# Normalisation of the next batch's query tokens moved from the Vector engine to the Scalar engine, with statistics, rstd and shift spread over the closing x1/FFN loop

A Trainium2 kernel in raw Bass, reviewed for correctness before it was run.

## The reference

~~~python
import numpy as np
import jax
import jax.numpy as jnp
def _softmax(x, axis=-1):
    return jax.nn.softmax(x, axis=axis)
def _gelu(x):
    return jax.nn.gelu(x, approximate=True)
def _silu(x):
    return jax.nn.silu(x)
def _sigmoid(x):
    return jax.nn.sigmoid(x)
def _layernorm(x, axis=-1, eps=1e-05):
    m = jnp.mean(x, axis=axis, keepdims=True)
    v = jnp.var(x, axis=axis, keepdims=True)
    return (x - m) / jnp.sqrt(v + eps)
def _scatter_add(tgt, idx, src, axis=0):
    return tgt.at[idx].add(src)
def _segment_sum(src, seg, n):
    return jax.ops.segment_sum(src, seg, n)
kernel_name = 'mk_xattn_ffn_d1_seqx_r2_d97cf2'
def setup_inputs(seed: int=0):
    np.random.seed(seed)
    _w = jnp.asarray
    def _rec_inputs():
        import jax
        import jax.numpy as jnp
        _rk = jax.random.key(seed)
        x = -0.0005207 + 1.001 * jax.random.normal(jax.random.fold_in(_rk, 1), (8, 1024, 512), jnp.float32)
        _lenS = 1024 - jax.random.randint(jax.random.fold_in(_rk, 7), (8,), 0, max(1, 1024 // 4) + 1, jnp.int32)
        _lenS2 = 2048 - jax.random.randint(jax.random.fold_in(_rk, 8), (8,), 0, max(1, 2048 // 4) + 1, jnp.int32)
        _ctx_1024P = jax.random.normal(jax.random.fold_in(_rk, 11), (8, 16, 512), jnp.float32)
        _ctx_1024c = jax.random.dirichlet(jax.random.fold_in(_rk, 511), 0.3 * jnp.ones((16,), jnp.float32), (8, 2048))
        _ctx_1024t = jnp.einsum('bsk,bkd->bsd', _ctx_1024c, _ctx_1024P)
        _ctx_1024t = _ctx_1024t * jax.lax.rsqrt(jnp.mean(jnp.square(_ctx_1024t)) + 1e-12) * 0.953939
        ctx_1024 = 2.81802e-05 + 1.00001 * (_ctx_1024t + 0.3 * jax.random.normal(jax.random.fold_in(_rk, 611), (8, 2048, 512), jnp.float32))
        _validS = jnp.arange(1024)[None, :] < _lenS[:, None]
        _validS2 = jnp.arange(2048)[None, :] < _lenS2[:, None]
        _causal = jnp.tril(jnp.ones((1024, 1024), dtype=bool))
        mask_BxS2_bf1 = jnp.ones((8, 2048), dtype=bool)
        return (x, ctx_1024, mask_BxS2_bf1)
    x, ctx_1024, mask_BxS2_bf1 = _rec_inputs()
    def _L0_xattn_setup():
        import jax, jax.numpy as jnp
        import numpy as np
        EMB = 512
        HEADS = 16
        HEAD_DIM = EMB // HEADS
        EPS = 1e-05
        def _layer_norm(x, gamma, beta):
            m = jnp.mean(x, axis=-1, keepdims=True)
            v = jnp.mean(jnp.square(x - m), axis=-1, keepdims=True)
            return (x - m) / jnp.sqrt(v + EPS) * gamma + beta
        key = jax.random.key(seed)
        ks = jax.random.split(key, 8)
        B, Tx, Tc = (2, 512, 4096)
        scale = 1.0 / np.sqrt(EMB)
        return {'x': jax.random.normal(ks[0], (B, Tx, EMB), dtype=jnp.float32), 'context': jax.random.normal(ks[1], (B, Tc, EMB), dtype=jnp.float32), 'context_mask': jnp.ones((B, Tc), dtype=bool), 'Wq': jax.random.normal(ks[2], (EMB, EMB), dtype=jnp.float32) * scale, 'Wk': jax.random.normal(ks[3], (EMB, EMB), dtype=jnp.float32) * scale, 'Wv': jax.random.normal(ks[4], (EMB, EMB), dtype=jnp.float32) * scale, 'Wo': jax.random.normal(ks[5], (EMB, EMB), dtype=jnp.float32) * scale, 'bo': jnp.zeros((EMB,), dtype=jnp.float32), 'g1': jnp.ones((EMB,), dtype=jnp.float32), 'b1': jnp.zeros((EMB,), dtype=jnp.float32), 'g2': jnp.ones((EMB,), dtype=jnp.float32), 'b2': jnp.zeros((EMB,), dtype=jnp.float32)}
    _L0_xattn_all = _L0_xattn_setup()
    _L0_xattn_in = {k: v for k, v in _L0_xattn_all.items() if k in ('Wq', 'Wk', 'Wv', 'Wo', 'bo', 'g1', 'b1', 'g2', 'b2')}
    del _L0_xattn_all
    def _L0_ffn_setup():
        import jax, jax.numpy as jnp
        import numpy as np
        BLOCK_SIZE = 32
        FP6_E2M3_MAX = 7.5
        def _build_fp6_e2m3_grid():
            vals = set()
            for bits in range(64):
                s = bits >> 5 & 1
                e = bits >> 3 & 3
                m = bits & 7
                v = m / 8.0 if e == 0 else (1.0 + m / 8.0) * 2.0 ** (e - 1)
                vals.add(-v if s else v)
            return np.array(sorted(vals), dtype=np.float32)
        _GRID = jnp.asarray(_build_fp6_e2m3_grid())
        def _nearest_on_grid(x, grid):
            idx = jnp.clip(jnp.searchsorted(grid, x), 0, grid.shape[0] - 1)
            idx_lo = jnp.maximum(idx - 1, 0)
            v_hi = grid[idx]
            v_lo = grid[idx_lo]
            return jnp.where(jnp.abs(x - v_lo) <= jnp.abs(x - v_hi), v_lo, v_hi)
        def _mx_quantize(t, eps=1e-30):
            rows, K = t.shape
            blocks = t.reshape(rows, K // BLOCK_SIZE, BLOCK_SIZE)
            scales = jnp.maximum(jnp.max(jnp.abs(blocks), axis=-1) / FP6_E2M3_MAX, eps)
            q = _nearest_on_grid(blocks / scales[..., None], _GRID)
            return (q, scales)
        key = jax.random.key(seed)
        k1, k2, k3 = jax.random.split(key, 3)
        x = jax.random.normal(k1, (8, 4096, 512), dtype=jnp.float32)
        weight = jax.random.normal(k2, (512, 512), dtype=jnp.float32) * 0.02
        bias = jax.random.normal(k3, (512,), dtype=jnp.float32) * 0.02
        return {'x': x, 'weight': weight, 'bias': bias}
    _L0_ffn_all = _L0_ffn_setup()
    _L0_ffn_in = {k: v for k, v in _L0_ffn_all.items() if k in ('weight', 'bias')}
    del _L0_ffn_all
    return {'x': x, 'ctx_1024': ctx_1024, 'mask_BxS2_bf1': mask_BxS2_bf1, 'L0_xattn_Wq': _L0_xattn_in['Wq'], 'L0_xattn_Wk': _L0_xattn_in['Wk'], 'L0_xattn_Wv': _L0_xattn_in['Wv'], 'L0_xattn_Wo': _L0_xattn_in['Wo'], 'L0_xattn_bo': _L0_xattn_in['bo'], 'L0_xattn_g1': _L0_xattn_in['g1'], 'L0_xattn_b1': _L0_xattn_in['b1'], 'L0_xattn_g2': _L0_xattn_in['g2'], 'L0_xattn_b2': _L0_xattn_in['b2'], 'L0_ffn_weight': _L0_ffn_in['weight'], 'L0_ffn_bias': _L0_ffn_in['bias']}
def reference(x, ctx_1024, mask_BxS2_bf1, L0_xattn_Wq, L0_xattn_Wk, L0_xattn_Wv, L0_xattn_Wo, L0_xattn_bo, L0_xattn_g1, L0_xattn_b1, L0_xattn_g2, L0_xattn_b2, L0_ffn_weight, L0_ffn_bias):
    import jax
    import jax.numpy as jnp
    def _L0_xattn_ref(x, context, context_mask, Wq, Wk, Wv, Wo, bo, g1, b1, g2, b2):
        import jax, jax.numpy as jnp
        import numpy as np
        EMB = 512
        HEADS = 16
        HEAD_DIM = EMB // HEADS
        EPS = 1e-05
        def _layer_norm(x, gamma, beta):
            m = jnp.mean(x, axis=-1, keepdims=True)
            v = jnp.mean(jnp.square(x - m), axis=-1, keepdims=True)
            return (x - m) / jnp.sqrt(v + EPS) * gamma + beta
        B, Tx, C = x.shape
        Tc = context.shape[1]
        xn = _layer_norm(x, g1, b1)
        cn = _layer_norm(context, g2, b2)
        q = (xn @ Wq.T).reshape(B, Tx, HEADS, HEAD_DIM)
        k = (cn @ Wk.T).reshape(B, Tc, HEADS, HEAD_DIM)
        v = (cn @ Wv.T).reshape(B, Tc, HEADS, HEAD_DIM)
        scores = jnp.einsum('bqhs,bkhs->bhqk', q, k) / np.sqrt(HEAD_DIM)
        scores = jnp.where(context_mask[:, None, None, :], scores, -jnp.inf)
        attn = jax.nn.softmax(scores, axis=-1)
        out = jnp.einsum('bhqk,bkhs->bqhs', attn, v).reshape(B, Tx, C)
        return out @ Wo.T + bo
    def _L0_ffn_ref(x, weight, bias):
        import jax, jax.numpy as jnp
        import numpy as np
        BLOCK_SIZE = 32
        FP6_E2M3_MAX = 7.5
        def _build_fp6_e2m3_grid():
            vals = set()
            for bits in range(64):
                s = bits >> 5 & 1
                e = bits >> 3 & 3
                m = bits & 7
                v = m / 8.0 if e == 0 else (1.0 + m / 8.0) * 2.0 ** (e - 1)
                vals.add(-v if s else v)
            return np.array(sorted(vals), dtype=np.float32)
        _GRID = jnp.asarray(_build_fp6_e2m3_grid())
        def _nearest_on_grid(x, grid):
            idx = jnp.clip(jnp.searchsorted(grid, x), 0, grid.shape[0] - 1)
            idx_lo = jnp.maximum(idx - 1, 0)
            v_hi = grid[idx]
            v_lo = grid[idx_lo]
            return jnp.where(jnp.abs(x - v_lo) <= jnp.abs(x - v_hi), v_lo, v_hi)
        def _mx_quantize(t, eps=1e-30):
            rows, K = t.shape
            blocks = t.reshape(rows, K // BLOCK_SIZE, BLOCK_SIZE)
            scales = jnp.maximum(jnp.max(jnp.abs(blocks), axis=-1) / FP6_E2M3_MAX, eps)
            q = _nearest_on_grid(blocks / scales[..., None], _GRID)
            return (q, scales)
        batch_shape = x.shape[:-1]
        in_features = x.shape[-1]
        x2 = x.astype(jnp.float32).reshape(-1, in_features)
        w2 = weight.astype(jnp.float32)
        xq, xs = _mx_quantize(x2)
        wq, ws = _mx_quantize(w2)
        xd = (xq * xs[..., None]).reshape(x2.shape)
        wd = (wq * ws[..., None]).reshape(w2.shape)
        out = xd @ wd.T + bias
        return out.reshape(*batch_shape, -1)
    x = x + _L0_xattn_ref(_layernorm(x, axis=-1), ctx_1024, mask_BxS2_bf1, L0_xattn_Wq, L0_xattn_Wk, L0_xattn_Wv, L0_xattn_Wo, L0_xattn_bo, L0_xattn_g1, L0_xattn_b1, L0_xattn_g2, L0_xattn_b2)
    x = x + _L0_ffn_ref(_layernorm(x, axis=-1), L0_ffn_weight, L0_ffn_bias)
    return x
_drawn_inputs = setup_inputs
def setup_inputs(seed=0):
    import zlib
    import numpy as np
    out = dict(_drawn_inputs(seed))
    spreads = {'L0_xattn_bo': (0.0, 0.1),
     'L0_xattn_g1': (1.0, 0.2),
     'L0_xattn_b1': (0.0, 0.452),
     'L0_xattn_g2': (1.0, 0.2),
     'L0_xattn_b2': (0.0, 0.1)}
    factors = {'L0_ffn_bias': 3.546}
    for name, (base, spread) in spreads.items():
        noise = np.random.default_rng([zlib.crc32(name.encode()), seed]).standard_normal(out[name].shape)
        drawn = base * np.exp(spread * noise) if base else spread * noise
        out[name] = jnp.asarray(drawn.astype(out[name].dtype))
    for name, factor in factors.items():
        out[name] = (out[name] * factor).astype(out[name].dtype)
    return out
~~~

## The kernel before

This version passed the check below.

Parts that the change does not touch are left out, as marked.

~~~python
from contextlib import ExitStack
import concourse.bass as bass
from concourse import mybir
F32, F16, F8, U8 = mybir.dt.float32, mybir.dt.float16, mybir.dt.float8e4, mybir.dt.uint8
ALU, ACT, AX = mybir.AluOpType, mybir.ActivationFunctionType, mybir.AxisListType
P = 128
def ds(start, n):
    return slice(start, start + n)
HALF = 512
EPS = 1e-5
MASK_K = MASK_Q = 60000.0
MAX_SCALE = 256.0
W_SCALE = 64.0
BLOCK = 32
FP6_MAX, SCALE_MIN = 7.5, 1e-30
FP8_STEP = 64.0
def apart(eng, mark):
    eng.sem_inc(mark, 1)
class Chain:
    def __init__(self, eng, sem, mark):
        self.eng, self.sem, self.mark, self.n = eng, sem, mark, 0
    def did(self, ins):
        ins.then_inc(self.sem, 1)
        self.n += 1
    def settle(self):
# ... lines 26 to 29 left out
def build(nc, x, ctx_in, mask, wqT, wkT, wvT, woT, bo, affine_in, w, wb, out):
    B, T, D = x.shape
    C = ctx_in.shape[1]
    H, HD = 16, D // 16
    CC = D // P
    G = H * HD // P
    J = P // HD
    assert (T, C, D, CC, G, J) == (1024, 2048, 512, 4, 4, 4)
    KT = C // P
    NU = 2 * G
    QT = HALF // P
    XCH, CCH = T // HALF, C // HALF
    NCH = XCH + CCH
    qk = lambda f: [("qk", f, i) for i in range(4)]
    vs = lambda f: [("v", f, i) for i in range(4)]
    FRONT = [p for f in range(NCH) for p in qk(f) + (vs(f) if XCH <= f < NCH - 2 else [])] + vs(NCH - 2) + vs(NCH - 1)
    PARTS = ((0, HD + 2, 2 * HD + 2), (2 * HD, 0, HD))
    MASK = (HD, 3 * HD)
    def piece(r, h):
        o, i = divmod(r, 4)
        return o // 2, 2 * (o % 2) + i // 2, 2 * h + i % 2
    HEAD = [(r, 0) for r in range(16)] + [(r, 1) for r in range(8, 16)]
    NHEAD = len(HEAD)
    DURING = dict(zip(FRONT[-16:], [3, 3, 3, 3] + [3, 3, 3, 3] + [0, 3, 3, 3] + [4, 4, 4, 3]))
    TURN_AFTER = FRONT[-2]
    CALLS_FIRST = XCH
    NEXT_AT = (2, 6)
    CALLS = CCH + T // P + len(NEXT_AT)
    def call_x1(b, i):
        return b * CALLS + CALLS_FIRST + CCH + i + 1 + (sum(a < i for a in NEXT_AT) if b + 1 < B else 0)
    call_next = lambda b, i: call_x1(b, i) + 1
    TURN_AT = 1
    NB = D // BLOCK
    SCALE = float(HD) ** -0.5
    TT = T // P
    split_dram = nc.dram_tensor("weights_split", [P, 3 * CC * D], F32, kind="Internal").ap()
    wd_dram = nc.dram_tensor("ffn_weights_quantised", [P, CC * D], F32, kind="Internal").ap()
    levels = nc.dram_tensor("levels", [2, HALF], F16, kind="Internal").ap()
    mask_dram = nc.dram_tensor("mask_rows", [B, C], F16, kind="Internal").ap()
    nc.disable_value_cache = True
    with ExitStack() as es:
        sb = lambda name, shape, dt: es.enter_context(nc.sbuf_tensor(name, shape, dt))
        sem = lambda name: es.enter_context(nc.semaphore(name))
        KA = sb("keys_stacked", [P, H * C], F16)
        QA = sb("queries_stacked", [P, NU * J * HALF], F16)
        V = sb("values", [P, KT * D], F32)
        WO, WD = (sb(f"w{n}T", [P, CC, D], F32) for n in "od")
        W3 = sb("wkT_wvT_wqT", [P, 3 * CC * D], F32)
        split = lambda t: t.bitcast(F16).rearrange("p (s c d) -> p s c d", s=2, c=CC)
        WK, WV, WQ = (split(W3[:, CC * D * i:CC * D * i + CC * D]) for i in range(3))
        R = sb("region", [P, 8192], F32)
        T4 = [split(R[:, 2048 * i:2048 * i + 2048]) for i in range(2)]
        XB = [t.rearrange("p (n d) -> p n d", n=4) for t in (R[:, 4096:6144], V[:, 12 * D:16 * D], V[:, 8 * D:12 * D])]
        chunk_tokens = lambda c: XB[(0, 1, 2, 0, 1, 0)[c]]
        PR = [R[:, 2048 * i:2048 * i + 2048] for i in range(4)]
        SUMS = [W3[:, J * HALF * i:J * HALF * (i + 1)] for i in range(3)] + \
            [sb("sums3", [P, J * HALF], F32)[:, :], WD[:, :, :].rearrange("p c d -> p (c d)")]
        KS = [t.bitcast(F16).rearrange("p (s g t) -> p s g t", s=2, g=G) for t in (R[:, 6144:8192], SUMS[3])]
        AO = QA[:, :].bitcast(F32)
        AO_UNIT = J * HALF // 2
        X1 = R[:, 0:4096].rearrange("p (i d) -> p i d", i=TT)
        XD = [V[:, D * i:D * i + D] for i in range(2)]
        XDT = [V[:, D * (2 + i):D * (3 + i)].rearrange("p (c t) -> p c t", c=CC) for i in range(2)]
        RL = sb("row_sums_inverse", [P, HALF], F32)
        TF = [RL[:, :], sb("tokens_full", [P, HALF], F32)[:, :]]
        TF_FIRST = [V[:, D * i:D * i + D] for i in (6, 7)]
        Y8 = [RL[:, P * i:P * i + P].bitcast(F8) for i in range(2)]
        bo_all, wb_all = V[:, 4 * D:5 * D], V[:, 5 * D:6 * D]
        ident = sb("ident", [P, P], F32)
        ones = sb("ones", [P, HD], F32)
        zeros = sb("zeros", [HD, P], F16)
        spare = sb("spare", [P, 4], F32)
        affine = sb("affine", [P, 4, CC], F32)
        stats = sb("stats", [P, 4, 6], F32)
        mv = sb("mean_var", [P, 4, 2], F32)
        ve = sb("var_eps", [P, 4], F32)
        rs = sb("rstd", [P, 4], F32)
        stats1 = sb("x1_stats", [P, 1, 6], F32)
        mv1, ve1, rs1, nb1 = (
            [sb(f"x1_{n}{i}", [P, w], F32) for i in range(2)]
            for n, w in (("mean_var", 2), ("var_eps", 1), ("rstd", 1), ("minus_mean_rstd", 1)))
        mhalf = sb("minus_half", [P, 4], F32)
        mpart = sb("max_parts", [P, 2, 2, 2, QT, 4], F32)
        nmax = sb("minus_max", [P, 2, J * QT], F32)
        mT = [sb(f"max_rows{i}", [J * QT, P], F16) for i in range(2)]
        amax, qscale, inv64 = (sb(n, [P, NB], F32) for n in ("amax", "qscale", "inv64"))
        scale64 = [sb(f"scale64_{i}", [P, NB], F32) for i in range(2)]
        PS = es.enter_context(nc.psum_tensor("banks", [P, 8, HALF], F32))
        MXB = [PS[:, 0:2, :], PS[:, 2:4, :]]
        bank = lambda c: PS[:, c, :]
        OB, LB = bank(6), bank(7)
        PJB = [OB, LB]
        LEAD = 4
        out_bank = lambda i: bank((0, 1, 6, 7)[i % LEAD])
        TURN = PS[0:J * QT, 4, 0:P]
        def score_bank(tile, j):
            if tile < 8:
                return bank(4 + j % 2), 2
            slot = 4 * (tile - 8) + j + ((tile, j) >= (10, 2))
            return bank((7, 4, 5)[slot % 3]), 2 if tile == 10 and j >= 2 else 3
        def buffers(n):
            return [(0, 1, 2, 3, 4), (3, 1, 0, 2, 4), (2, 1, 3, 0, 4)][n % 3]
# ... lines 132 to 137 left out
        s_fl = sem("ffn_weights_loaded")
        s_tf = sem("full_tokens_copied")
        s_tl = sem("tokens_low_part")
        s_wr = sem("projection_weights_loaded")
        s_id = sem("ident_steps")
        s_cst = sem("constants_set")
        s_msk = sem("mask_steps")
        s_mdr = sem("mask_rows_stored")
        s_mk = sem("mask_row_loaded")
        s_x = [sem(f"tokens_loaded{i}") for i in range(3)]
        s_ve = sem("variance_ready")
        s_rs = sem("rstd_ready")
        s_nx = sem("tokens_normalised")
        s_tp = sem("transposed")
        s_te = sem("transposed_copied")
        s_pj = sem("projected")
        s_k1 = sem("high_part_written")
        s_k2 = sem("low_part_written")
        s_vv = sem("values_written")
        s_kd = [[sem(f"stacked_rows_stored{i}_{h}") for h in range(2)] for i in range(2)]
        s_mxf = sem("max_scores_made")
        s_mxd = sem("max_scores_reduced")
        s_nm = sem("maxima_ready")
        s_mt = sem("maxima_transposed")
        s_mc = sem("maxima_copied")
# ... lines 163 to 192 left out
        def _(e):
            x_chunks = lambda b: x[ds(b, 1)].rearrange("a (c n p) d -> p (a c) n d", p=P, n=4)
            def tokens(c, src):
                e.dma_start(chunk_tokens(c), src).then_inc(s_x[c % 3], 16)
            for i, src in enumerate((wkT, wvT, wqT)):
                e.dma_start(W3[:, CC * D * i:CC * D * i + CC * D].rearrange("p (c d) -> p c d", c=CC),
# ... lines 199 to 228 left out
            for b in range(0, B):
                xb = x_chunks(b)
                def context_tokens(c, turned):
                    e.wait_ge(s_tp, b * (CC * NCH) + CC * (turned + 1))
                    tokens(c, context_chunks(b)[:, c - XCH])
                def stack(c):
                    parts = (0, 0, 1) if c >= XCH else (0, 1, 0)
                    for h in range(2):
                        gs = slice(2 * h, 2 * h + 2)
                        e.wait_ge(s_k2, (b * NCH + c) * G + 2 * h + 2)
                        for i, part in enumerate(parts):
                            for j in range(J):
# ... lines 241 to 290 left out
            for c in range(3):
                e.wait_ge(s_x[c], B * NCH // 3 * 16)
            e.wait_ge(s_wr, B * 16)
        @blk.gpsimd
        def _(e):
# ... lines 296 to 302 left out
            for i, (s, n) in enumerate(((s_oc, 1), (s_on, 1), (s_an, 1), (s_out[1], 16))):
                e.memset(spare[:, i:i + 1], 0.0).then_inc(s, n)
            e.memset(mhalf[:, :], -0.5).then_inc(s_pr, 2)
            e.wait_ge(s_pr, 2)
            e.memset(QA[0:1, 0:HALF], MAX_SCALE).then_inc(s_cst, 1)
            e.memset(QA[0:1, HALF:2 * HALF], MASK_Q).then_inc(s_cst, 1)
            e.wait_ge(s_cst, 2)
            e.wait_ge(s_w, 16 * 4)
            e.tensor_copy(R[0:B, 2048:2048 + C], R[0:B, 0:C // 4].bitcast(U8)).then_inc(s_msk, 1)
            e.wait_ge(s_msk, 1)
            e.tensor_scalar(R[0:B, 1024:1024 + C // 2].bitcast(F16), R[0:B, 2048:2048 + C], MASK_K, -MASK_K,
                            ALU.mult, ALU.add).then_inc(s_msk, 1)
            def rstd(count, var=ve, out=rs):
                e.wait_ge(s_ve, count)
                e.tensor_tensor(out[:, :], var[:, :], mhalf[:, 0:var.shape[1]], ALU.pow).then_inc(s_rs, 1)
            for c in range(CALLS_FIRST):
                rstd(c + 1)
            e.wait_ge(s_mdr, 32)
            for b in range(0, B):
                def low_tokens(b, c, full, call=None):
                    for cc in range(CC):
                        e.wait_ge(s_te, b * (CC * NCH) + (CC * c + cc + 1))
                        e.tensor_tensor(T4[c % 2][:, 1, cc, :], full[cc % 2], T4[c % 2][:, 0, cc, :],
                                        ALU.subtract).then_inc(s_tl, 1)
                        if cc == 0 and call:
                            rstd(call)
                if b == 0:
                    low_tokens(0, 0, TF_FIRST)
                for c in range(1, NCH):
                    low_tokens(b, c, TF, b * CALLS + (CALLS_FIRST + c + 2 - XCH) if c + 1 < NCH else None)
                for g in range(0, G):
                    for q in range(2):
                        n = b * NU + 2 * g + q
                        def pair(p, dst, halfway=None):
                            i = 2 * (p % 2)
                            for h in range(2):
                                half = ds(2 * HALF * h, 2 * HALF)
                                e.wait_ge(s_ex, n * (KT * J) + (2 * p + 1) * J + 2 * h + 4)
                                e.tensor_tensor(SUMS[dst][:, half], PR[i][:, half], PR[i + 1][:, half],
                                                ALU.add).then_inc(s_pr, 1)
                                if h == 0 and halfway:
                                    halfway()
                        first, one, two, three, second = buffers(2 * g + q)
                        end = g == G - 1 and q == 1
                        late = b * (2 * NU - 2) + 2 * (2 * g + q)
                        def merge(i, p, src):
                            e.wait_ge(s_pr, n * 14 + 2 + 2 * (p + 1))
                            if i > 0:
                                e.wait_ge(s_acc, (3 * n + i) * 16)
                            e.dma_start(SUMS[first], SUMS[src], accum_op=ALU.add).then_inc(s_acc, 16)
                        def merge_late(p, src):
                            e.wait_ge(s_pr, n * 14 + 2 + 2 * (p + 1))
# ... lines 355 to 361 left out
                        if n > 0:
                            e.wait_ge(s_acc, 3 * n * 16)
                        pair(0, first, merge_last if g + q > 0 else None)
                        pair(1, one)
                        merge(0, 1, one)
                        if 2 <= 2 * g + q < NU - 1:
                            e.wait_ge(s_inv, n - 1)
                            ao = AO[:, ds((2 * g + q - 2) * AO_UNIT, HALF)]
                            e.tensor_tensor(ao, ao, RL[:, :], ALU.mult).then_inc(s_an, 1)
                        e.wait_ge(s_pv, n * KT + 4 + 3)
                        pair(2, two)
# ... lines 373 to 393 left out
                def x1_rstd(i):
                    var, out, shift = ve1[i % 2], rs1[i % 2], nb1[i % 2]
                    e.wait_ge(s_ve, call_x1(b, i))
                    if i >= 2:
                        e.wait_ge(s_nz, b * TT + i - 1)
                    e.tensor_tensor(out[:, :], var[:, :], mhalf[:, 0:1], ALU.pow).then_inc(s_rn, 1)
                    e.wait_ge(s_rn, b * TT + i + 1)
                    e.tensor_scalar(shift[:, :], mv1[i % 2][:, 0:1], out[:, :], -1.0,
                                    ALU.mult, ALU.mult).then_inc(s_rs, 1)
                def full_size(i):
                    e.wait_ge(s_qd, b * TT + i + 1)
                    e.tensor_tensor(XD[i % 2].rearrange("p (k e) -> p k e", e=BLOCK),
                                    Y8[i % 2].rearrange("p (k e) -> p k e", e=BLOCK),
                                    scale64[i % 2][:, :].rearrange("p (k o) -> p k o", o=1)
                                    .broadcast_to([P, NB, BLOCK]), ALU.mult).then_inc(s_xd, 1)
                out_bias(0)
                out_bias(1)
                for i in range(TT + 1):
                    if i > 0:
                        full_size(i - 1)
                    if i < TT:
                        x1_rstd(i)
                    if i > 0:
                        e.tensor_tensor(X1[:, i - 1, :], X1[:, i - 1, :], wb_all, ALU.add).then_inc(s_fb, 1)
                    if i + 2 < TT:
                        out_bias(i + 2)
                    if i in NEXT_AT and b + 1 < B:
                        rstd(call_next(b, i))
                if b + 1 < B:
                    low_tokens(b + 1, 0, TF_FIRST)
        @blk.vector
        def _(e):
            ch = Chain(e, s_dve, s_aparts[2])
            sums_turned = TF[1].rearrange("p (k e) -> p k e", e=HD)
            def norm_stats(tiles, stats, mean_var, var, twice=False):
                for i, t in enumerate(tiles):
                    ch.did(e.bn_stats(stats[:, i, :], t))
                    if i == 1:
                        yield
                ch.settle_apart()
                for i in range(len(tiles)):
                    ch.did(e.bn_aggr(mean_var[:, i, :], stats[:, i, :]))
                ch.settle()
                if twice:
                    e.tensor_scalar(var, mean_var[:, :, 1], 1 + EPS, EPS * EPS, ALU.mult, ALU.add).then_inc(s_ve, 1)
                else:
                    e.tensor_scalar(var, mean_var[:, :, 1], EPS, None, ALU.add).then_inc(s_ve, 1)
            def centre(dst, src, mean, rstd):
                return e.tensor_scalar(dst, src, mean, rstd, ALU.subtract, ALU.mult)
            def norm(c, b, call):
                tiles = [chunk_tokens(c)[:, i, :] for i in range(4)]
                twice = c < XCH
                e.wait_ge(s_x[c % 3], b * (NCH // 3 * 16) + c // 3 * 16 + 16)
                yield from norm_stats(tiles, stats, mv, ve[:, :], twice)
                yield
                e.wait_ge(s_rs, call)
                for i in range(4):
                    ins = centre(tiles[i], tiles[i], mv[:, i, 0:1], rs[:, i:i + 1])
                    if i == 1:
                        yield
                ins.then_inc(s_nx, 1)
            def fp6_small(t, y8, scale):
                tb = t.rearrange("p (k e) -> p k e", e=BLOCK)
                yb = y8.rearrange("p (k e) -> p k e", e=BLOCK)
                ch.did(e.tensor_reduce(amax[:, :], tb, AX.X, ALU.max, apply_absolute_value=True))
                ch.settle()
                ch.did(e.tensor_scalar(qscale[:, :], amax[:, :], 1.0 / FP6_MAX, SCALE_MIN, ALU.mult, ALU.max))
                ch.settle()
                ch.did(e.reciprocal(inv64[:, :], qscale[:, :]))
                ch.did(e.tensor_scalar(scale[:, :], qscale[:, :], FP8_STEP, None, ALU.mult))
                ch.settle()
                ch.did(e.tensor_scalar(inv64[:, :], inv64[:, :], 1.0 / FP8_STEP, None, ALU.mult))
                ch.settle_apart()
                return e.tensor_tensor(yb, tb, inv64[:, :].rearrange("p (k o) -> p k o", o=1)
                                       .broadcast_to([P, NB, BLOCK]), ALU.mult, saturate=False)
            def fp6(t):
                ch.did(fp6_small(t, Y8[0], scale64[0]))
                ch.settle_apart()
                tb, yb = (v.rearrange("p (k e) -> p k e", e=BLOCK) for v in (t, Y8[0]))
                return e.tensor_tensor(tb, yb, scale64[0][:, :].rearrange("p (k o) -> p k o", o=1)
                                       .broadcast_to([P, NB, BLOCK]), ALU.mult)
            e.wait_ge(s_wf, 48)
            for i in range(3):
                e.wait_ge(s_wh, i + 1)
                vi = split(V[:, CC * D * i:CC * D * (i + 1)])
                e.scalar_tensor_tensor(vi[:, 1, :, :].rearrange("p c d -> p (c d)"), W3[:, CC * D * i:CC * D * (i + 1)],
                                       W_SCALE, vi[:, 0, :, :].rearrange("p c d -> p (c d)"),
                                       ALU.mult, ALU.subtract).then_inc(s_wl, 1)
            e.wait_ge(s_w, 16 * 4)
            for n in range(4):
                fp6(XB[0][:, n, :]).then_inc(s_xd, 1)
            def queries_tokens(b, calls):
                yield from norm(0, b, calls[0])
                yield
# ... lines 488 to 490 left out
            for b in range(B):
                def low_part(f, i):
                    j = FRONT.index(("qk", f, i))
                    e.wait_ge(s_k1, b * (NCH * G) + G * f + i + 1)
                    e.scalar_tensor_tensor(KS[f % 2][:, 1, i, :], PJB[j % 2], 1.0 / W_SCALE, KS[f % 2][:, 0, i, :],
                                           ALU.mult, ALU.subtract).then_inc(s_k2, 1)
                NH = 2 * J * QT * NU
                def reduce_half(idx, parity, buf, r, h):
# ... lines 499 to 507 left out
                def unit(g, q, last):
# ... lines 509 to 520 left out
                    def normalise(m, n):
                        e.wait_ge(s_inv, m + 1)
                        ao = AO[:, ds(n * AO_UNIT, HALF)]
                        e.tensor_tensor(ao, ao, RL[:, :], ALU.mult).then_inc(s_an, 1)
                    end = last and q == 1
                    if not end:
# ... lines 527 to 549 left out
                for j, (p, f, i) in enumerate(FRONT):
                    if j > 0 and FRONT[j - 1][0] == "qk":
                        low_part(*FRONT[j - 1][1:])
                    if p == "qk" and i == 0:
                        parts = iter(())
                        if f + 2 < NCH:
                            parts = norm(f + 2, b, b * CALLS + (CALLS_FIRST + f + 3 - XCH))
                    if p == "qk":
                        next(parts, None)
                    for _ in range(DURING.get((p, f, i), 0)):
                        r, u = HEAD[done % NHEAD]
                        reduce_half(done, done % 2, u, r, done // NHEAD)
                        done += 1
                        if done == NHEAD + 16:
                            maxima(0, 0, NHEAD + 16)
                for t in range(QT):
                    max_row(2 * NHEAD + 2 * t, 1, t)
                for g in range(0, G - 1):
                    unit(g, 0, False)
                    unit(g, 1, False)
                unit(G - 1, 0, True)
                unit(G - 1, 1, True)
                parts = queries_tokens(b + 1, [call_next(b, i) for i in NEXT_AT]) if b + 1 < B else iter(())
                def x1_tile(i):
                    e.wait_ge(s_op, b * TT + i + 1)
                    e.wait_ge(s_xb, b * TT + i + 1)
                    e.tensor_tensor(X1[:, i, :], out_bank(i), X1[:, i, :], ALU.add).then_inc(s_x1, 1)
                    e.wait_ge(s_x1, b * TT + i + 1)
                    if i >= 2:
                        e.wait_ge(s_rs, call_x1(b, i - 2))
                        e.wait_ge(s_nz, b * TT + i - 1)
                    for _ in norm_stats([X1[:, i, :]], stats1, mv1[i % 2][:, :].rearrange("p (i s) -> p i s", i=1),
                                        ve1[i % 2][:, :]):
                        pass
                def quantise(i):
                    e.wait_ge(s_nz, b * TT + i + 1)
                    if i >= 2:
                        e.wait_ge(s_xd, 4 + b * TT + i - 1)
                    fp6_small(XD[i % 2], Y8[i % 2], scale64[i % 2]).then_inc(s_qd, 1)
                def y_tile(i):
                    e.wait_ge(s_ff, b * TT + i + 1)
                    e.wait_ge(s_fb, b * TT + i + 1)
                    e.tensor_tensor(X1[:, i, :], bank(4 + i % 2), X1[:, i, :], ALU.add).then_inc(s_y, 1)
                for i in range(TT + 3):
                    if 1 <= i <= TT:
                        quantise(i - 1)
                    if i < TT:
                        x1_tile(i)
                    if i >= 3:
                        y_tile(i - 3)
                    if i >= 1:
                        next(parts, None)
        @blk.scalar
        def _(e):
            e.wait_ge(s_wf, 48)
            for i in range(3):
                vi = split(V[:, CC * D * i:CC * D * (i + 1)])
                e.activation(vi[:, 0, :, :].rearrange("p c d -> p (c d)"), W3[:, CC * D * i:CC * D * (i + 1)],
                             ACT.Copy, scale=W_SCALE).then_inc(s_wh, 1)
            for n in range(4):
                e.wait_ge(s_tt, n + 1)
                e.activation(WD[:, :, n * P:n * P + P], PS[:, n % 2, :].rearrange("p (c t) -> p c t", c=CC),
                             ACT.Copy).then_inc(s_tc, 1)
            e.wait_ge(s_mdr, 32)
            for b in range(0, B):
                def turned(b, c, buf, x_side, ccs=range(CC), full=TF, first_bank=4):
                    for cc in ccs:
                        k = CC * c + cc
                        e.wait_ge(s_tp, b * (CC * NCH) + k + 1)
                        if k >= 2:
                            e.wait_ge(s_tl, b * (CC * NCH) + k - 1)
                        for dst, done in ((full[cc % 2], s_tf), (T4[buf][:, 0, cc, :], s_te)):
                            e.activation(dst, bank(first_bank + cc % 2), ACT.Identity,
                                         bias=affine[:, 2 * x_side + 1, cc:cc + 1],
                                         scale=affine[:, 2 * x_side, cc:cc + 1]).then_inc(done, 1)
                def high_part(f, i, j):
                    if f > 1 and i % 2 == 0:
                        e.wait_ge(s_kd[f % 2][i // 2], (b * NCH // 2 + f // 2) * (16 * 3 * J))
                    e.wait_ge(s_pj, b * len(FRONT) + j + 1)
                    e.activation(KS[f % 2][:, 0, i, :], PJB[j % 2], ACT.Copy, scale=1.0 / W_SCALE).then_inc(s_k1, 1)
                def value(f, i, j):
                    e.wait_ge(s_pj, b * len(FRONT) + j + 1)
                    e.activation(V[:, ds((4 * (f - XCH) + i) * D, D)], PJB[j % 2], ACT.Copy,
                                 scale=1.0 / W_SCALE).then_inc(s_vv, 1)
                def exps(m, g, k, u, halfway=None):
                    kt = 4 * k + u
                    e.wait_ge(s_pv, m * KT + kt + (2 if kt in (2, 3) else 1))
                    for j in range(J):
                        if j % 2 == 0 and kt >= 4 and kt % 2 == 0:
# ... lines 639 to 642 left out
                        e.activation(PR[u % 4][:, j * HALF:j * HALF + HALF], score_bank(kt, j)[0], ACT.Exp,
                                     scale=SCALE).then_inc(s_ex, 1)
                        if j == 1 and halfway:
                            halfway()
                def turned_maxima(n, buf):
                    e.wait_ge(s_mt, b * NU + n + 1)
                    e.activation(mT[buf][:, :], TURN, ACT.Copy, scale=1.0 / MAX_SCALE).then_inc(s_mc, 1)
                def unit(g, q, last):
                    n = 2 * g + q
# ... lines 652 to 675 left out
                    if not end:
                        exps(m + 1, ng, 0, 0, outputs)
                    else:
                        outputs()
                        row_sums(m, KT)
                if b == 0:
                    turned(0, 0, 0, 1, range(CC), TF_FIRST, 6)
                for j, (p, f, i) in enumerate(FRONT):
                    if p == "qk":
                        high_part(f, i, j)
                        if 0 <= i + 1 - TURN_AT < 2 and f + 1 < NCH:
                            if f == 0 and i + 1 == TURN_AT:
                                e.wait_ge(s_out[1], b * 64 + 16)
                            turned(b, f + 1, (f + 1) % 2, int(f + 1 < XCH), range(CC // 2 * (i + 1 - TURN_AT), CC // 2 * (i + 2 - TURN_AT)))
                    else:
                        value(f, i, j)
                    if (p, f, i) == TURN_AFTER:
# ... lines 693 to 699 left out
                for i in range(TT + 2):
                    if i >= 2:
                        k = i - 2
                        e.wait_ge(s_tt, 4 + b * TT + k + 1)
                        if k >= 2:
                            e.wait_ge(s_ff, b * TT + k - 1)
                        e.activation(XDT[k % 2], bank(2 + k % 2).rearrange("p (c t) -> p c t", c=CC),
                                     ACT.Copy).then_inc(s_tc, 1)
                    if i < TT:
                        e.wait_ge(s_rs, call_x1(b, i))
                        e.activation(XD[i % 2], X1[:, i, :], ACT.Identity, bias=nb1[i % 2][:, :],
                                     scale=rs1[i % 2][:, :]).then_inc(s_nz, 1)
                    if i == TT:
                        e.wait_ge(s_out[0], b * 64 + 64)
                    if i >= TT and b + 1 < B:
                        turned(b + 1, 0, 0, 1, range(2 * (i - TT), 2 * (i - TT) + 2), TF_FIRST, 6)
                apart(e, s_aparts[1])
        @blk.tensor
        def _(e):
            def turn(dst, src):
                for i in range(4):
                    mm = e.transpose(dst[:, i * P:i * P + P], src(i), ident[:, :])
                return mm
            e.wait_ge(s_id, 2)
            for n in range(4):
                e.wait_ge(s_xd, n + 1)
                if n >= 2:
                    e.wait_ge(s_tc, n - 1)
                turn(bank(n % 2), lambda c: XB[0][:, n, c * P:c * P + P]).then_inc(s_tt, 1)
            e.wait_ge(s_tc, 4)
            e.wait_ge(s_w, 16 * 4)
            for b in range(0, B):
                def turn_chunk(b, c, first_bank=4):
                    e.wait_ge(s_nx, b * NCH + c + 1)
                    if c == 1 and b > 0:
                        e.wait_ge(s_y, b * TT)
                    for cc in range(CC):
                        k = CC * c + cc
                        if k >= 2:
                            e.wait_ge(s_te, b * (CC * NCH) + k - 1)
                        turn(bank(first_bank + cc % 2), lambda i: chunk_tokens(c)[:, i, cc * P:cc * P + P]).then_inc(s_tp, 1)
                        yield
                def contract(bank, lhs, rhs):
                    for cc in range(CC):
                        mm = e.matmul(bank, lhs(cc), rhs(cc), start=(cc == 0), stop=(cc == CC - 1))
                    return mm
                def contract_split(bank, lhs, rhs, beside, turning):
                    for cc in range(CC):
                        for i, (p, r) in enumerate(((0, 0), (0, 1), (1, 0))):
                            mm = e.matmul(bank, lhs(p, cc), rhs(r, cc), start=(cc == 0 and i == 0),
                                          stop=(cc == CC - 1 and i == 2))
                        next(beside, None)
                        if cc % 2 == 0:
                            next(turning, None)
                    return mm
                def front():
# ... lines 756 to 759 left out
                    done = 0
                    def head(first, n):
                        for d in range(first, first + n):
                            if d in (0, NHEAD):
                                c = XCH + CCH // 2 if d == 0 else NCH
                                for parity in range(2):
                                    e.wait_ge(s_kd[parity][0], (b * NCH // 2 + c // 2) * (16 * 3 * J))
                            if d == 0:
                                e.wait_ge(s_mk, 16 * H + b * 64 + 64)
# ... lines 769 to 772 left out
                    for j, (p, f, i) in enumerate(FRONT):
                        if p == "qk" and i == 0:
                            e.wait_ge(s_tl, b * (CC * NCH) + CC * (f + 1))
                        if j >= 2:
                            p2, f2, i2 = FRONT[j - 2]
                            if p2 == "qk":
                                e.wait_ge(s_k2, b * (NCH * G) + G * f2 + i2 + 1)
                            else:
                                e.wait_ge(s_vv, b * KT + 4 * (f2 - XCH) + i2 + 1)
                        tok = T4[f % 2]
                        if p == "qk" and i == TURN_AT and f + 1 < NCH:
# ... lines 784 to 787 left out
                        if p == "qk":
                            W = WK if f >= XCH else WQ
                            contract_split(PJB[j % 2], lambda s, cc: W[:, s, cc, i * P:i * P + P],
                                           lambda s, cc: tok[:, s, cc, :], beside, turning).then_inc(s_pj, 1)
                        else:
                            contract_split(PJB[j % 2], lambda s, cc: tok[:, s, cc, i * P:i * P + P],
                                           lambda s, cc: WV[:, s, cc, :], beside, turning).then_inc(s_pj, 1)
                        if (p, f, i) == TURN_AFTER:
                            turn_maxima(b * NU, 0)
                NH = 2 * J * QT * NU
                STR = 3 * HD + 2
# ... lines 799 to 806 left out
                def turn_maxima(m, buf):
                    e.wait_ge(s_nm, m + 1)
                    e.matmul(TURN, nmax[:, buf, :], ident[:, :], start=True, stop=True).then_inc(s_mt, 1)
                def step(m, ex, ka, qa, v, u, tile, row=None, after=None, sums=(), end=False, between=None, scores=True,
                         weigh=True, fresh=None, closing=False, turning=True):
                    if row:
# ... lines 813 to 912 left out
                for parity in range(2):
                    e.wait_ge(s_kd[parity][1], (b + 1) * NCH // 2 * (16 * 3 * J))
                e.wait_ge(s_mr, 64 * (b * NU) + 64)
                e.wait_ge(s_vv, b * KT + KT)
# ... lines 917 to 922 left out
                def out_project(i):
# ... lines 924 to 931 left out
                    contract(out_bank(i), lambda cc: AO[:, ds((2 * cc + i // 4) * AO_UNIT + i % 4 * P, P)],
                             lambda cc: WO[:, cc, :]).then_inc(s_op, 1)
                def turn_quantised(k):
                    e.wait_ge(s_xd, 4 + b * TT + k + 1)
                    if k >= 2:
                        e.wait_ge(s_tc, 4 + b * TT + k - 1)
                    turn(bank(2 + k % 2), lambda c: XD[k % 2][:, c * P:c * P + P]).then_inc(s_tt, 1)
                def ffn(k):
                    e.wait_ge(s_tc, 4 + b * TT + k + 1)
# ... lines 941 to 944 left out
                    contract(bank(4 + k % 2), lambda cc: XDT[k % 2][:, cc, :],
                             lambda cc: WD[:, cc, :]).then_inc(s_ff, 1)
                first_turns = turn_chunk(b + 1, 0, 6) if b + 1 < B else iter(())
                for i in range(LEAD):
# ... lines 949 to 966 left out
def kernel(x, ctx_1024, mask_BxS2_bf1, L0_xattn_Wq, L0_xattn_Wk, L0_xattn_Wv, L0_xattn_Wo, L0_xattn_bo,
# ... lines 968 to 981 left out
    aps = [nc.dram_tensor(f"in_{k}", a.shape, mybir.dt.from_np(a.dtype), kind="ExternalInput").ap()
           for k, a in ins.items()]
    y = nc.dram_tensor("out", ins["x"].shape, F32, kind="ExternalOutput").ap()
# ... lines 985 to 988 left out
~~~

## The change

The closing loop of each batch already computes the token statistics for the next batch's two query chunks. This version takes the centring pass off the Vector engine. GpSimd makes the rstd and minus-mean-times-rstd per token, and the Scalar engine applies them in place with one `Identity` activation per tile. The second chunk moves to the end of the loop (`NEXT_AT = (2, T // P - 1)`), and `token_stats` waits for the preceding rstd call so that the shared `stats`, `mv` and `ve` tiles can be reused.

~~~diff
--- before.py
+++ after.py
@@ -52,9 +52,9 @@
     NHEAD = len(HEAD)
     DURING = dict(zip(FRONT[-16:], [3, 3, 3, 3] + [3, 3, 3, 3] + [0, 3, 3, 3] + [4, 4, 4, 3]))
     TURN_AFTER = FRONT[-2]
     CALLS_FIRST = XCH
-    NEXT_AT = (2, 6)
+    NEXT_AT = (2, T // P - 1)
     CALLS = CCH + T // P + len(NEXT_AT)
     def call_x1(b, i):
         return b * CALLS + CALLS_FIRST + CCH + i + 1 + (sum(a < i for a in NEXT_AT) if b + 1 < B else 0)
     call_next = lambda b, i: call_x1(b, i) + 1
@@ -107,8 +107,9 @@
         stats1 = sb("x1_stats", [P, 1, 6], F32)
         mv1, ve1, rs1, nb1 = (
             [sb(f"x1_{n}{i}", [P, w], F32) for i in range(2)]
             for n, w in (("mean_var", 2), ("var_eps", 1), ("rstd", 1), ("minus_mean_rstd", 1)))
+        nb = sb("minus_mean_rstd", [P, 4], F32)
         mhalf = sb("minus_half", [P, 4], F32)
         mpart = sb("max_parts", [P, 2, 2, 2, QT, 4], F32)
         nmax = sb("minus_max", [P, 2, J * QT], F32)
         mT = [sb(f"max_rows{i}", [J * QT, P], F16) for i in range(2)]
@@ -146,8 +147,9 @@
         s_mk = sem("mask_row_loaded")
         s_x = [sem(f"tokens_loaded{i}") for i in range(3)]
         s_ve = sem("variance_ready")
         s_rs = sem("rstd_ready")
+        s_nr = sem("next_rstd_made")
         s_nx = sem("tokens_normalised")
         s_tp = sem("transposed")
         s_te = sem("transposed_copied")
         s_pj = sem("projected")
@@ -318,15 +320,25 @@
             for c in range(CALLS_FIRST):
                 rstd(c + 1)
             e.wait_ge(s_mdr, 32)
             for b in range(0, B):
-                def low_tokens(b, c, full, call=None):
+                def next_rstd(c):
+                    e.wait_ge(s_ve, call_next(b, NEXT_AT[c]))
+                    e.wait_ge(s_nx, (b + 1) * NCH + c)
+                    e.tensor_tensor(rs[:, :], ve[:, :], mhalf[:, :], ALU.pow).then_inc(s_nr, 1)
+                    e.wait_ge(s_nr, 2 * (b * XCH + c) + 1)
+                    e.tensor_tensor(nb[:, :], mv[:, :, 0], rs[:, :], ALU.mult).then_inc(s_nr, 1)
+                    e.wait_ge(s_nr, 2 * (b * XCH + c) + 2)
+                    e.tensor_scalar(nb[:, :], nb[:, :], -1.0, None, ALU.mult).then_inc(s_rs, 1)
+                def low_tokens(b, c, full, call=None, halfway=None):
                     for cc in range(CC):
                         e.wait_ge(s_te, b * (CC * NCH) + (CC * c + cc + 1))
                         e.tensor_tensor(T4[c % 2][:, 1, cc, :], full[cc % 2], T4[c % 2][:, 0, cc, :],
                                         ALU.subtract).then_inc(s_tl, 1)
                         if cc == 0 and call:
                             rstd(call)
+                        if cc == 1 and halfway:
+                            halfway()
                 if b == 0:
                     low_tokens(0, 0, TF_FIRST)
                 for c in range(1, NCH):
                     low_tokens(b, c, TF, b * CALLS + (CALLS_FIRST + c + 2 - XCH) if c + 1 < NCH else None)
@@ -416,12 +428,12 @@
                     if i > 0:
                         e.tensor_tensor(X1[:, i - 1, :], X1[:, i - 1, :], wb_all, ALU.add).then_inc(s_fb, 1)
                     if i + 2 < TT:
                         out_bias(i + 2)
-                    if i in NEXT_AT and b + 1 < B:
-                        rstd(call_next(b, i))
+                    if i == NEXT_AT[0] and b + 1 < B:
+                        next_rstd(0)
                 if b + 1 < B:
-                    low_tokens(b + 1, 0, TF_FIRST)
+                    low_tokens(b + 1, 0, TF_FIRST, halfway=lambda: next_rstd(1))
         @blk.vector
         def _(e):
             ch = Chain(e, s_dve, s_aparts[2])
             sums_turned = TF[1].rearrange("p (k e) -> p k e", e=HD)
@@ -439,13 +451,17 @@
                 else:
                     e.tensor_scalar(var, mean_var[:, :, 1], EPS, None, ALU.add).then_inc(s_ve, 1)
             def centre(dst, src, mean, rstd):
                 return e.tensor_scalar(dst, src, mean, rstd, ALU.subtract, ALU.mult)
+            def token_stats(c, b, call):
+                e.wait_ge(s_x[c % 3], b * (NCH // 3 * 16) + c // 3 * 16 + 16)
+                if call > 1:
+                    e.wait_ge(s_rs, call - 1)
+                yield from norm_stats([chunk_tokens(c)[:, i, :] for i in range(4)], stats, mv, ve[:, :], c < XCH)
             def norm(c, b, call):
                 tiles = [chunk_tokens(c)[:, i, :] for i in range(4)]
                 twice = c < XCH
-                e.wait_ge(s_x[c % 3], b * (NCH // 3 * 16) + c // 3 * 16 + 16)
-                yield from norm_stats(tiles, stats, mv, ve[:, :], twice)
+                yield from token_stats(c, b, call)
                 yield
                 e.wait_ge(s_rs, call)
                 for i in range(4):
                     ins = centre(tiles[i], tiles[i], mv[:, i, 0:1], rs[:, i:i + 1])
@@ -568,9 +584,9 @@
                     unit(g, 0, False)
                     unit(g, 1, False)
                 unit(G - 1, 0, True)
                 unit(G - 1, 1, True)
-                parts = queries_tokens(b + 1, [call_next(b, i) for i in NEXT_AT]) if b + 1 < B else iter(())
+                parts = [token_stats(c, b + 1, call_next(b, NEXT_AT[c])) if b + 1 < B else iter(()) for c in range(XCH)]
                 def x1_tile(i):
                     e.wait_ge(s_op, b * TT + i + 1)
                     e.wait_ge(s_xb, b * TT + i + 1)
                     e.tensor_tensor(X1[:, i, :], out_bank(i), X1[:, i, :], ALU.add).then_inc(s_x1, 1)
@@ -594,12 +610,15 @@
                     if 1 <= i <= TT:
                         quantise(i - 1)
                     if i < TT:
                         x1_tile(i)
+                    if i == TT + 1:
+                        for _ in parts[1]:
+                            pass
                     if i >= 3:
                         y_tile(i - 3)
-                    if i >= 1:
-                        next(parts, None)
+                    if 1 <= i <= NEXT_AT[0]:
+                        next(parts[0], None)
         @blk.scalar
         def _(e):
             e.wait_ge(s_wf, 48)
             for i in range(3):
@@ -621,8 +640,15 @@
                         for dst, done in ((full[cc % 2], s_tf), (T4[buf][:, 0, cc, :], s_te)):
                             e.activation(dst, bank(first_bank + cc % 2), ACT.Identity,
                                          bias=affine[:, 2 * x_side + 1, cc:cc + 1],
                                          scale=affine[:, 2 * x_side, cc:cc + 1]).then_inc(done, 1)
+                def centred(c, first, n):
+                    e.wait_ge(s_rs, call_next(b, NEXT_AT[c]))
+                    for i in range(first, first + n):
+                        ins = e.activation(chunk_tokens(c)[:, i, :], chunk_tokens(c)[:, i, :], ACT.Identity,
+                                           bias=nb[:, i:i + 1], scale=rs[:, i:i + 1])
+                    if first + n == 4:
+                        ins.then_inc(s_nx, 1)
                 def high_part(f, i, j):
                     if f > 1 and i % 2 == 0:
                         e.wait_ge(s_kd[f % 2][i // 2], (b * NCH // 2 + f // 2) * (16 * 3 * J))
                     e.wait_ge(s_pj, b * len(FRONT) + j + 1)
@@ -708,12 +734,16 @@
                     if i < TT:
                         e.wait_ge(s_rs, call_x1(b, i))
                         e.activation(XD[i % 2], X1[:, i, :], ACT.Identity, bias=nb1[i % 2][:, :],
                                      scale=rs1[i % 2][:, :]).then_inc(s_nz, 1)
+                    if i in (4, 5) and b + 1 < B:
+                        centred(0, (i - 4) * 2, 2)
                     if i == TT:
                         e.wait_ge(s_out[0], b * 64 + 64)
                     if i >= TT and b + 1 < B:
                         turned(b + 1, 0, 0, 1, range(2 * (i - TT), 2 * (i - TT) + 2), TF_FIRST, 6)
+                if b + 1 < B:
+                    centred(1, 0, 4)
                 apart(e, s_aparts[1])
         @blk.tensor
         def _(e):
             def turn(dst, src):
~~~

## The check

The check is the build for the chip, then a run in the instruction-level simulator with its race detector on. The run must end, and the outputs must be finite and agree with the reference within bounds. The ways it can end:

A. it passes
B. a data race: two accesses to the same memory (SBUF, PSUM or DRAM) that nothing orders, a PSUM bank conflict among them
C. a semaphore race: a wait that different increments can meet, or an increment or clear that is not ordered with a wait and can change what the wait sees
D. deadlock or hang: instructions wait on each other for ever, whether the build finds the cycle, the simulator stops, or the run times out
E. NaN or inf turns up in an output or on the way
F. wrong values: finite, but they differ from the reference by more than the check allows
G. a read of memory that was never written or still holds another tile's data, or an access out of bounds
H. the build refuses the kernel: no space, an operand or instruction that the hardware rules do not allow, or a check of the builder such as low-precision accumulation
I. the chip stops the program with an error

## The review, before the run

**Call numbering.** `s_ve` and `s_rs` each count one step per call. `CALLS` stays 4 + 8 + 2 = 14. For b = 0:
- The first two query chunks are calls 1–2 and the context chunks are 3–6.
- `call_x1(0, 0..2)` = 7, 8, 9, and `call_next(0, 2)` = 10.
- `call_x1(0, 3..7)` = 11..15, and `call_next(0, 7)` = 16.
- The next batch's first context call is 14 + 2 + 1 = 17.

GpSimd's order matches. `next_rstd(0)` follows `x1_rstd(2)`. `next_rstd(1)` follows `x1_rstd(7)` and precedes call 17. Vector's intended `s_ve` order matches as well.

**Least trusted place: the new wait in `token_stats`, and where the generator is advanced.** The code is `if call > 1: e.wait_ge(s_rs, call - 1)`. It runs before the first `bn_stats`, so the first `next` on the generator emits it.

`parts[0]` is built with `call_next(b, NEXT_AT[0])`, which is 10 for b = 0. The wait is therefore `s_rs >= 9`, and 9 is `call_x1(0, 2)`. The generator is advanced by `if 1 <= i <= NEXT_AT[0]: next(parts[0], None)`, so the first advance comes at i = 1. The only yield is in `norm_stats` after tile 1, so the wait lands in Vector's stream at i = 1.

Vector's stream around it is:
- i = 0: `x1_tile(0)`, giving `s_ve` = 7.
- i = 1: `quantise(0)`, then `x1_tile(1)`, giving `s_ve` = 8, then the wait for `s_rs >= 9`.
- i = 2: `quantise(1)`, then `x1_tile(2)`, which would give `s_ve` = 9.

The ninth increment of `s_rs` comes from GpSimd's `x1_rstd(2)`, which begins with `e.wait_ge(s_ve, call_x1(b, i))`, that is `s_ve >= 9`. Only `x1_tile(2)` supplies that, and it sits behind the blocked wait in Vector's program order. Vector waits for GpSimd and GpSimd waits for Vector, with both counters at 8.

No other visible code supplies the ninth increment of `s_rs`. A spare increment in an elided line would have put the passing version's call counts out of step. Scalar stops at `s_rs >= 9` for tile 2, and Tensor stops behind them.

The old `norm` had no such entry wait. Its only `s_rs` wait came after both statistics halves, so starting at i = 1 was harmless.

**Other uses of the entry wait.**
- Initial chunks: call 1 skips it, and call 2 needs `s_rs >= 1`. Safe.
- Context chunks of batch 0: call f + 3 needs f + 2, which the preceding norm has already awaited. Safe.
- `parts[1]`: it runs at i = 9 and needs 15 = `call_x1(0, 7)`. `x1_tile(7)` was issued at i = 7. Safe.

**Buffers.**
- `ve` and `mv`: the second chunk's overwrite follows `s_rs >= 15`, which is after `next_rstd(0)` read them.
- `rs` and `nb`: `next_rstd` rewrites them only after `e.wait_ge(s_nx, (b + 1) * NCH + c)`. For c = 1 that requires Scalar to have finished `centred(0, ...)`.
- `s_nr`: two steps per call, thresholds 2(2b + c) + 1 and + 2, and only GpSimd uses it.
- `s_nx`: Scalar's two increments per later batch replace Vector's two, so the total of 6 per batch holds.
- `low_tokens` with `halfway`: Scalar's `turned` for cc = 2 and 3 needs `s_tl` counts 1 and 2, both produced before `next_rstd(1)`. No second cycle.

**Numerics and build.** `x*rs + (-mean*rs)` equals the old centring up to rounding, and the `twice` variance formula is kept. `nb` adds 16 bytes per partition under a distinct tensor name, and one semaphore is added. Neither looks like a limit problem.

**First failure.** Everything up to batch 0's closing loop only gains ordering, so no earlier race is expected. Starting the generator at i = 2, or placing the wait after its yield, would remove the cycle.

Chances: A 2%, B 1%, C 1%, D 94%, E 0.3%, F 0.5%, G 0.4%, H 0.6%, I 0.2%.

Forecast: D

## The result

The version deadlocked.

~~~text
DeadlockException: Deadlock detected!
simulate(): machine quiescent with 51 timeline(s) still parked — deadlock:
  core 0 I-15399: parked on SemWait { wait: SyncWait { sync_type: semaphore, id: 119, ant_name: Some("rstd_ready"), wait_mode: sem_ge_imm, wait_value: Some(9), wait_reg: None }, receive_overhead_ns: 8 }
  core 0 I-15401: parked on DeviceAcquire { device: Engine { engine: Activation, component: WAIT_STAGE }, role: OTHER, parts: DeviceParts { mask: 65535, mode: 0 } }
  core 0 I-15403: parked on DeviceAcquire { device: Engine { engine: Activation, component: WAIT_STAGE }, role: OTHER, parts: DeviceParts { mask: 65535, mode: 0 } }
  core 0 I-15405: parked on DeviceAcquire { device: Engine { engine: Activation, component: WAIT_STAGE }, role: OTHER, parts: DeviceParts { mask: 65535, mode: 0 } }
  core 0 I-2453: parked on SemWait { wait: SyncWait { sync_type: semaphore, id: 156, ant_name: Some("quantised_small"), wait_mode: sem_ge_imm, wait_value: Some(2), wait_reg: None }, receive_overhead_ns: 35 }
  core 0 I-2455: parked on DeviceAcquire { device: Engine { engine: Pool, component: WAIT_STAGE }, role: OTHER, parts: DeviceParts { mask: 65535, mode: 0 } }
  core 0 I-310: parked on SemWait { wait: SyncWait { sync_type: semaphore, id: 162, ant_name: Some("y_made"), wait_mode: sem_ge_imm, wait_value: Some(1), wait_reg: None }, receive_overhead_ns: 0 }
  core 0 I-31280: parked on DeviceAcquire { device: Engine { engine: PE, component: WAIT_STAGE }, role: OTHER, parts: DeviceParts { mask: 65535, mode: 0 } }
  core 0 I-31280: parked on SemWait { wait: SyncWait { sync_type: semaphore, id: 157, ant_name: Some("quantised"), wait_mode: sem_ge_imm, wait_value: Some(6), wait_reg: None }, receive_overhead_ns: 29 }
  core 0 I-31281: parked on DeviceAcquire { device: Engine { engine: PE, component: WAIT_STAGE }, role: OTHER, parts: DeviceParts { mask: 65535, mode: 0 } }
  core 0 I-31282: parked on DeviceAcquire { device: Engine { engine: PE, component: WAIT_STAGE }, role: OTHER, parts: DeviceParts { mask: 65535, mode: 0 } }
  core 0 I-31283: parked on DeviceAcquire { device: Engine { engine: PE, component: WAIT_STAGE }, role: OTHER, parts: DeviceParts { mask: 65535, mode: 0 } }
  core 0 I-31285: parked on DeviceAcquire { device: Engine { engine: PE, component: WAIT_STAGE }, role: OTHER, parts: DeviceParts { mask: 65535, mode: 0 } }
  core 0 I-31286: parked on DeviceAcquire { device: Engine { engine: PE, component: WAIT_STAGE }, role: OTHER, parts: DeviceParts { mask: 65535, mode: 0 } }
[cut]
~~~

## The repair

A later version passed the same check. Against the failing version:

~~~diff
--- before.py
+++ after.py
@@ -448,19 +448,19 @@
                 ch.settle()
                 if twice:
                     e.tensor_scalar(var, mean_var[:, :, 1], 1 + EPS, EPS * EPS, ALU.mult, ALU.add).then_inc(s_ve, 1)
                 else:
                     e.tensor_scalar(var, mean_var[:, :, 1], EPS, None, ALU.add).then_inc(s_ve, 1)
             def centre(dst, src, mean, rstd):
                 return e.tensor_scalar(dst, src, mean, rstd, ALU.subtract, ALU.mult)
             def token_stats(c, b, call):
                 e.wait_ge(s_x[c % 3], b * (NCH // 3 * 16) + c // 3 * 16 + 16)
-                if call > 1:
+                if c >= XCH:
                     e.wait_ge(s_rs, call - 1)
                 yield from norm_stats([chunk_tokens(c)[:, i, :] for i in range(4)], stats, mv, ve[:, :], c < XCH)
             def norm(c, b, call):
                 tiles = [chunk_tokens(c)[:, i, :] for i in range(4)]
                 twice = c < XCH
                 yield from token_stats(c, b, call)
                 yield
                 e.wait_ge(s_rs, call)
                 for i in range(4):
~~~

## Why

The fault is the entry wait in the new `token_stats`, together with the trip at which its generator is first advanced:

`if call > 1:`
`e.wait_ge(s_rs, call - 1)`

For batch 0, `call_x1(0, 2)` is 2 + 4 + 2 + 1 = 9, so `call_next(0, 2)` is 10 and the wait asks for `s_rs` at 9. The line `if 1 <= i <= NEXT_AT[0]:` first advances the generator at i = 1. The wait stands before the first yield, so Vector meets it at i = 1.

Vector's code order is:
- At i = 0 it runs `x1_tile(0)`.
- At i = 1 it runs `quantise(0)`, `x1_tile(1)` and then the wait.
- At i = 2 it would run `quantise(1)` and then `x1_tile(2)`.

GpSimd's code order is:
- At i = 0 it runs `x1_rstd(0)`, which brings `s_rs` to 7.
- At i = 1 it runs `full_size(0)` and `x1_rstd(1)`, which brings `s_rs` to 8.
- At i = 2 it runs `full_size(1)` and only then `x1_rstd(2)`, which would supply 9.

`full_size(1)` waits for `s_qd` at 2. That increment comes from `quantise(1)`, which follows Vector's wait. So Vector waits for an increment behind GpSimd's `full_size(1)`, and GpSimd waits for an increment behind Vector's wait. Even past `full_size(1)`, `x1_rstd(2)` would still need `s_ve` at 9, which comes from `x1_tile(2)`.

The message fits these numbers. `quantised_small` at 2, with a parked Pool instruction printed after it, matches `full_size(1)`. `quantised` at 6, among PE entries, matches `turn_quantised(1)`: 4 + 1 + 1. `y_made` at 1 is the first output tile, which Vector would make only at i = 3.

The printed `rstd_ready` entry at 9 is followed by parked Activation instructions. It is most likely Scalar's wait for `call_x1(0, 2)`. Vector's own entry is not identifiable in the printed part. The list is cut, so Vector's place in the cycle rests on the code and on the repair.

The repair changes one condition, `if call > 1:` to `if c >= XCH:`. The query chunks then start without the wait, so both statistics halves can be interleaved at i = 1 and 2 and Vector goes on to `quantise(1)`.

This cures the fault, because query chunks have their order from other lines:
- The first half writes only `stats`, which no other engine is seen to use.
- Before `parts[0]` overwrites `mv` and `ve`, the last context chunk's `norm` has already waited for `s_rs` at 6.
- Before `parts[1]` does, `x1_tile(5)` has waited for `call_x1(0, 3)` = 11, which comes after `next_rstd(0)` at 10.

For context chunks the wait stays. Vector no longer centres the query chunk before it, and the first context chunk of batch 1 waits for 17 - 1 = 16, the end of `next_rstd(1)`. For the other context chunks the preceding `norm` has already awaited that count. The repaired version passed with the race detector on.

`nb`, `s_nr`, `centred`, the `halfway` call and the second entry of `NEXT_AT` have no part in the fault. The repair leaves all of them as they were.

## On a chip

The chip would hang too: the waits are real semaphore waits in the engines' own streams, and no increment can reach them. "Debugging Trainium Hangs" lists an unsatisfiable set of semaphore waits as a cause of kernel hangs; no chip run is shown.

## The review in hindsight

The forecast was right, and so was the cause. The deciding step was to place the wait at the generator's first advance instead of where the function is defined: "so the first advance comes at i = 1". Putting the number 9 beside `x1_tile(2)` at i = 2 then gave the cycle.

Two details were loose. The review closed the cycle through `s_ve >= 9` in `x1_rstd(2)`. In GpSimd's loop `full_size(i - 1)` stands before `x1_rstd(i)`, so the engine stops one step earlier, on `s_qd` at 2. The message shows that wait. The cycle named is also real, but it is the second obstacle.

The suggestion "Starting the generator at i = 2" is incomplete. With one advance at i = 2 only the first half would be emitted. With a second advance at i = 3 it would follow `x1_tile(3)`, so the `s_ve` step numbered 10 would belong to that tile instead of the query chunk. With the call numbers and the place of the advance in the trip as they are, both halves would have to be drained at i = 2. Moving the wait behind the yield does put it after `x1_tile(2)`. All of these are not run.

## What to carry to other kernels

When a wait is added at the head of a generator that is advanced piecemeal, find the loop trip of its first advance, because the wait enters the engine's stream there. Work out the awaited count, find which instruction supplies that increment, and check that nothing it depends on stands later in the waiting engine's own stream. A wait shared by several callers should be counted once per caller: here for the query chunks it was redundant and, for the one started at i = 1, fatal.
